# A change to a kernel

A Trainium2 kernel in raw Bass. Each change is traced through the code before it is run; then its result is given, and at the end why.

## The inputs

From the reference program:

~~~python
kernel_name = 'mk_gps_d2_gnn_r32_f79c3d'
~~~

The reference program's inputs, by name, type and shape:

~~~text
x: float32 [625, 256]
src: int32 [20000]
dst: int32 [20000]
L0_gnn_W: float32 [4, 256, 64]
L0_gnn_a_src: float32 [4, 64]
L0_gnn_a_dst: float32 [4, 64]
L0_mix_kln_weight: float32 [8, 1, 32]
L0_mix_kln_bias: float32 [8, 1, 32]
L0_mix_vln_weight: float32 [8, 1, 32]
L0_mix_vln_bias: float32 [8, 1, 32]
L0_ffn_Wr: float32 [256, 8]
L0_ffn_br: float32 [8]
L0_ffn_W1: float32 [8, 256, 256]
L0_ffn_b1: float32 [8, 256]
L0_ffn_g1: float32 [8, 256]
L0_ffn_be1: float32 [8, 256]
L0_ffn_m1: float32 [8, 256]
L0_ffn_v1: float32 [8, 256]
L0_ffn_W2: float32 [8, 256, 256]
L0_ffn_b2: float32 [8, 256]
L0_ffn_g2: float32 [8, 256]
L0_ffn_be2: float32 [8, 256]
L0_ffn_m2: float32 [8, 256]
L0_ffn_v2: float32 [8, 256]
L0_ffn_Wo: float32 [8, 256, 256]
L0_ffn_bo: float32 [8, 256]
L1_gnn_W1: float32 [256, 512]
L1_gnn_b1: float32 [512]
L1_gnn_W2: float32 [512, 512]
L1_gnn_b2: float32 [512]
L1_gnn_W3: float32 [512, 512]
L1_gnn_b3: float32 [512]
L1_gnn_Wfc: float32 [512, 256]
L1_gnn_bfc: float32 [256]
L1_mix_Wq: float32 [256, 8, 256]
L1_mix_bq: float32 [8, 256]
L1_mix_Wk: float32 [256, 8, 256]
L1_mix_bk: float32 [8, 256]
L1_mix_Wv: float32 [256, 8, 256]
L1_mix_bv: float32 [8, 256]
L1_mix_Wo: float32 [8, 256, 256]
L1_mix_bo: float32 [256]
L1_mix_proj: float32 [256, 256]
L1_mix_W1: float32 [256, 256]
L1_mix_bias1: float32 [256]
L1_mix_W2: float32 [256, 256]
L1_mix_bias2: float32 [256]
L1_mix_g1: float32 [256]
L1_mix_beta1: float32 [256]
L1_mix_g2: float32 [256]
L1_mix_beta2: float32 [256]
L1_ffn_router_w1: float32 [256, 128]
L1_ffn_router_b1: float32 [128]
L1_ffn_router_w2: float32 [128, 6]
L1_ffn_router_b2: float32 [6]
L1_ffn_expert_w1: float32 [6, 256, 256]
L1_ffn_expert_b1: float32 [6, 256]
L1_ffn_expert_w2: float32 [6, 256, 256]
L1_ffn_expert_b2: float32 [6, 256]
L1_ffn_expert_w3: float32 [6, 256, 256]
L1_ffn_expert_b3: float32 [6, 256]
~~~

## The kernel

This version passes the check below. Parts that the changes do not touch are left out, as marked.

~~~python
from contextlib import ExitStack
import numpy as np
import concourse.bass as bass
from concourse import mybir
F32 = mybir.dt.float32
F16 = mybir.dt.float16
F32R = mybir.dt.float32r
BF16 = mybir.dt.bfloat16
I32 = mybir.dt.int32
U16 = mybir.dt.uint16
ALU = mybir.AluOpType
ACT = mybir.ActivationFunctionType
AX = mybir.AxisListType
N = 625
R = 125
T = N // R
D = 256
P = 128
# ... lines 19 to 22 left out
EP = 125
CHUNKS = NE // EP
BANK = 512
LO = 313
# ... lines 27 to 29 left out
GROUP = 32
# ... lines 31 to 36 left out
TILE_PASSES = ((0, 0), (0, 1), (1, 0))
GH, GO = 4, 64
LEAK = 0.2
SPARE = 2
EARLY = 3
FAR = 1e30
BATCH_NORM = ("b", "g", "be", "m", "v")
E0 = 8
EXPERT_WEIGHTS = (("W1", "W2", "Wo"), ("expert_w1", "expert_w2", "expert_w3"))
WQ, WK, WV, WO = range(4)
MH, MO = 8, 32
class Own:
    def __init__(self, eng, sem):
        self.eng, self.sem, self.count = eng, sem, 0
    def add(self, instruction):
        self.count += 1
        instruction.then_inc(self.sem, 1)
    def settle(self):
        self.eng.wait_ge(self.sem, self.count)
# ... lines 56 to 58 left out
    def sb(self, name, shape, dt=F32):
        return self.ctx.enter_context(self.nc.sbuf_tensor(f"{self.part}_{name}", shape, dt))
# ... lines 61 to 64 left out
    def sem(self, name):
        return self.nc.alloc_semaphore(f"{self.part}_{name}")
def wait_for_room(eng, g):
    for sem, count in g.free:
# ... lines 69 to 75 left out
def rest(engine, parts, whole, at=()):
    hi, lo = parts
    at = at or slice(None)
    return engine.tensor_tensor(lo[at], whole[at], hi[at].bitcast(F32), ALU.subtract)
# ... lines 80 to 103 left out
def moments(nc, own, w, src):
    for t in range(T):
        tile_moments(nc, own, w, src, t)
    all_moments(nc, own, w)
def standardize(nc, own, w, nth, src, dst, done):
    own.eng.wait_ge(w.rstd_ready, nth + 1)
# ... lines 110 to 127 stand in the diff
def tile_standardize(nc, own, w, src, dst, t, rstd_ready, done):
    own.eng.wait_ge(rstd_ready, t + 1)
    nc.vector.tensor_scalar(dst[:, t, :], src[:, t, :], w.mv[:, t, 0:1], w.rstd[:, t:t + 1], ALU.subtract, ALU.mult).then_inc(done, 1)
def first_weights_high(act, nc, g, entry, whole):
    for m in range(3):
        nc.scalar.copy(g.w_parts[0][:, m], whole[m][:]).then_inc(entry.w_hi, 1)
# ... lines 134 to 142 left out
        mm = nc.tensor.transpose(g.rt[t - EARLY][:, k * R:(k + 1) * R], g.xn[:, t, k * P:(k + 1) * P], g.ident[0:R, 0:R])
# ... lines 144 to 151 left out
def split_late_high(act, nc, g, entry, t):
    act.wait_ge(entry.turned, t - EARLY + 2)
    to, src = late_columns(g, g.xT_parts[0], t)
    nc.scalar.copy(to, src).then_inc(entry.high, 1)
# ... lines 156 to 162 left out
    to, src = late_columns(g, g.xT, t)
# ... lines 164 to 170 left out
def split_late_low(dve, nc, g, entry, t):
    dve.wait_ge(entry.high, t - EARLY + 2)
    to, src = late_columns(g, g.xT_parts[1], t)
    nc.vector.tensor_tensor(to, src, late_columns(g, g.xT_parts[0], t)[0].bitcast(F32), ALU.subtract).then_inc(entry.low, 1)
# ... lines 175 to 183 left out
    mm = product(pe, nc, [(g.fm[f][:, half, 0:CH], at)], KB, lambda i, k: g.w_parts[i][:, 0, k, f * P:(f + 1) * P], lambda j, k: g.xT_parts[j][:, k],
                 left_low=(entry.w_lo, 1), right_low=(entry.low, tiles))
# ... lines 186 to 195 left out
def count_mix_and_attend(nc, inp, g):
    with ExitStack() as ctx:
# ... lines 198 to 204 left out
        dst_space, src_space = a.sb("dst_space", [EP, GROUP * (N + 1) // 2]), a.sb("src_space", [EP, GROUP * (LO + 1) // 2])
# ... lines 206 to 215 left out
        key, val = (work[:, i].rearrange("p (t d) -> p t d", t=T) for i in (3, 4))
# ... lines 217 to 242 stand in the diff
        consts, zeros = a.sem("consts"), a.sem("zeros")
        hot, src_hot, away_ready, split_edges, hot_used, counted, unloaded, decoded = (
            a.sem(n) for n in ("hot", "src_hot", "away_ready", "split_edges", "hot_used", "counted", "unloaded", "decoded"))
        vec = a.sem("vec")
        xn_ready, xt_mm, xt_ready, h_mm, h_ready = (a.sem(n) for n in ("xn_ready", "xt_mm", "xt_ready", "h_mm", "h_ready"))
        dev_ready, sq_ready, kv_in, kv_ready, kv_mm, kv_block, out_mm, base = (
            a.sem(n) for n in ("dev_ready", "sq_ready", "kv_in", "kv_ready", "kv_mm", "kv_block", "out_mm", "base"))
# ... lines 250 to 259 stand in the diff
        PARS = 2 * len(BATCH_NORM) * E0
# ... lines 261 to 263 left out
        def _(sp):
            sp.dma_start(dst_i[:], inp["dst"].rearrange("(p c) -> p c", p=EP)).then_inc(edges_in, 16)
# ... lines 266 to 285 left out
        def _(pool_eng):
            own = Own(pool_eng, pool)
            nc.gpsimd.iota(node_no[:], [[1, N + 1]], base=0, channel_multiplier=0,
                           allow_small_or_imprecise_dtypes=True).then_inc(consts, 1)
            nc.gpsimd.memset(g.ones[:], 1.0).then_inc(consts, 1)
# ... lines 291 to 301 stand in the diff
            nc.gpsimd.memset(g.h[:, :, :, GO:GO + 1], 1.0).then_inc(zeros, 1)
            for part in range(2):
# ... lines 304 to 310 stand in the diff
            own.add(nc.gpsimd.tensor_single_scalar(var[:], var[:], 1.0 / (MO - 1), ALU.mult))
            own.settle()
            own.add(nc.gpsimd.tensor_tensor(var[:], var[:], half[:], ALU.pow))
# ... lines 314 to 320 stand in the diff
            own.add(nc.gpsimd.tensor_tensor(bias, bias, mean_, ALU.subtract))
            own.settle()
            own.add(nc.gpsimd.tensor_tensor(var_, var_, exponent[:], ALU.pow))
            own.settle()
            own.add(nc.gpsimd.tensor_tensor(scale, scale, var_, ALU.mult))
            own.settle()
# ... lines 327 to 333 stand in the diff
            dve.wait_ge(edges_in, 32)
# ... lines 335 to 422 left out
            def last_counts(t):
                dve.wait_ge(unloaded, T * (GROUPS - 1) + t + 1)
                if t == 0:
                    dve.wait_ge(decoded, GROUPS - 1)
                    own.settle()
# ... lines 428 to 460 stand in the diff
                own.settle()
                nc.vector.tensor_tensor(agg[:, b], sums[:, :, 0:GO], den[:, b].unsqueeze(2).to_broadcast([R, GH, GO]), ALU.mult).then_inc(agg_made, 1)
                dve.wait_ge(agg_made, t + 1)
# ... lines 464 to 499 stand in the diff
                for body in bodies:
                    before = (body + group * BODIES - 1) * PER_BODY
                    act.wait_ge(src_hot, before + 1)
                    for n, j in enumerate(SCALAR_HOT):
                        c = body * UNROLL + (j + 1 + GROUP * group)
                        nc.scalar.activation(away[:, n], node_no[:, 0:LO + 1], ACT.Abs, bias=neg_column[:, c:c + 1]).then_inc(away_ready, 1)
                    for n, j in enumerate(SCALAR_HOT):
# ... lines 507 to 511 left out
                        nc.scalar.activation(hot_src[:, i, :], away[:, n], ACT.Relu,
                                             bias=field[:, c:c + 1], scale=neg_field[:, c:c + 1]).then_inc(src_hot, 1)
# ... lines 514 to 548 left out
            for k in range(KB):
                for b in range(P // MO):
                    q = slice(b * MO, (b + 1) * MO)
                    last = nc.scalar.mul(kv[q, k, q], aux[k][q, q], 1.0 / N)
            last.then_inc(kv_block, 1)
            source_hots(3, (2,))
# ... lines 555 to 616 stand in the diff
        def _(pe):
            def count(group, i, first=False, last=False):
                for t in range(T):
                    if first and group:
# ... lines 621 to 678 left out
            for t in range(T):
                if t == T - 1:
                    pe.wait_ge(score_copied, 1)
                for k in range(KB):
                    at = (t % 2) * D + k * P
# ... lines 684 to 699 stand in the diff
                    if t:
                        pe.wait_ge(used, GH * (t - 1) + h + 1)
# ... lines 702 to 734 stand in the diff
            pe.wait_ge(zeros, 6)
# ... lines 736 to 741 stand in the diff
                first_product(pe, nc, g, entry, 1, f)
class Shared:
    def __init__(self, a):
        self.ident, self.ones = a.sb("ident", [P, P]), a.sb("ones", [P, P])
        self.xn, self.x1 = a.sb("xn", [R, T, D]), a.sb("x1", [R, T, D])
# ... lines 747 to 751 left out
        self.aux = a.ps("aux", [P, BANK])
        self.all_edges = a.sb("edges", [P, T, NF])
        self.edges = self.all_edges[0:R]
        self.deg = a.sb("deg", [R, T])
        self.affine = a.sb("affine", [P, 2, len(BATCH_NORM), KB * E0])
        self.stats, self.mv = a.sb("stats", [R, T, 6]), a.sb("mv", [R, T, 2])
        self.rstd, self.minus_half = a.sb("rstd", [R, T]), a.sb("minus_half", [R, T])
        self.shift = a.sb("shift", [R, T])
        self.var_ready, self.rstd_ready = a.sem("var_ready"), a.sem("rstd_ready")
class Entry:
    def __init__(self, a, whole):
        self.xn, self.turned, self.high, self.low, self.whole, self.w_hi, self.w_lo, self.fm_done = (
            a.sem(n) for n in ("xn", "turned", "high", "low", "whole", "w_hi", "w_lo", "fm_done"))
# ... lines 765 to 768 left out
    g.score_src, g.score_dst = a.sb("score_src", [R, T, GH]), a.sb("score_dst", [R, T, GH])
def share_first_weights(g, a):
    g.first_w = [a.sb(f"w{m}", [P, KB, D]) for m in range(3)]
    g.first_w_in = a.sem("w_in")
# ... lines 773 to 776 left out
def share_heads(g, a, H, KD):
    g.head_raw = [a.sb(f"raw{m}", [P, KB, D]) for m in range(4)]
    g.proj = a.sb("proj", [P, KB, KD])
    g.hb = a.sb("hb", [H, 2, KD])
    g.bo = a.sb("bo", [R, D])
    g.wv_first, g.bv_row = a.sb("wv_first", [P, KD]), a.sb("bv_row", [1, KD])
# ... lines 783 to 788 stand in the diff
    g.wv_shifted, g.wv_biased = a.sem("wv_shifted"), a.sem("wv_biased")
    g.head_w_hi = [g.entries[1].w_hi if m == WK else a.sem(f"w_hi{m}") for m in range(4)]
    g.head_w_lo = [g.entries[1].w_lo if m == WK else a.sem(f"w_lo{m}") for m in range(4)]
    g.proj_mm, g.proj_hi, g.proj_lo, g.hb_mm, g.hb_ready = (a.sem(n) for n in ("proj_mm", "proj_hi", "proj_lo", "hb_mm", "hb_ready"))
def load_head_weights(sp, inp, g, h, m):
    if m == WO:
        src = inp["L1_mix_Wo"][bass.ds(h, 1)].rearrange("a (k p) d -> p (a k) d", p=P)
    else:
        src = inp["L1_mix_" + ("Wq", "Wk", "Wv")[m]][:, bass.ds(h, 1)].rearrange("(k p) a m -> p k (a m)", p=P)
    sp.dma_start(g.head_raw[m][:], src).then_inc(g.head_w_in[m], 16)
    if m == WV:
        first = inp["L1_mix_Wv"][0:1, bass.ds(h, 1)].rearrange("b a m -> b (a m)")
        sp.dma_start(g.wv_first[:], first.to_broadcast([P, first.shape[1]])).then_inc(g.head_w_in[m], 16)
        sp.dma_start(g.bv_row[:], inp["L1_mix_bv"][bass.ds(h, 1)]).then_inc(g.head_w_in[m], 16)
def shift_head_values(pool_eng, nc, g, h):
    pool_eng.wait_ge(g.head_w_in[WV], h * 48 + 48)
    raw = g.head_raw[WV]
# ... lines 806 to 820 left out
    g.xn_parts = a.parts("xn", [R, T, D])
    g.adj = a.parts("adj", [R, T, NF])
    g.att = a.sb("att", [R, T, D])
# ... lines 824 to 840 left out
def spare_matmuls(nc, g, bank, n):
    for _ in range(n):
        nc.tensor.matmul(bank[:, 0:P], g.ones[:], g.ones[:], start=True, stop=True)
def run_experts(nc, inp, g, layer, out=None):
    pre = f"L{layer}_ffn_"
    top2 = layer == 1
    W = [inp[pre + n] for n in EXPERT_WEIGHTS[layer]]
    E = W[0].shape[0]
    BEFORE = (E0 // 2 * 48 if top2 else 0, -48)
    PAIRS = E // 2
    BANKS = (T + 1) // 2
    with ExitStack() as ctx:
        a = Scope(nc, ctx, f"ffn{layer}")
        raw = [g.first_w, [a.sb(f"raw1_{m}", [P, KB, D]) for m in range(3)]]
# ... lines 855 to 862 left out
        big, sums, best, second = (a.sb(n, [R, T]) for n in ("big", "sums", "best", "second"))
# ... lines 864 to 866 left out
        fm, rt, aux = g.fm, g.rt, g.aux
        gate_in, w_in, second_in = g.gate_in[layer], [g.first_w_in, a.sem("w_in1")], g.second_w_in
        entry, after = g.entries[2 if top2 else 0], g.entries[1]
        order_ready, rh_mm, rh_ready, tile_var, tile_rstd = (a.sem(n) for n in ("order_ready", "rh_mm", "rh_ready", "tile_var", "tile_rstd"))
        logit_mm, shifted, exped, gt_mm, gt_ready = (
            a.sem(n) for n in ("logit_mm", "shifted", "exped", "gt_mm", "gt_ready"))
        fm_done, w_hi, w_lo = entry.fm_done, entry.w_hi, entry.w_lo
        fm_free, rt_done, rt_free, hid_hi, hid_lo = (a.sem(n) for n in ("fm_free", "rt_done", "rt_free", "hid_hi", "hid_lo"))
        vec, pool, stored = a.sem("vec"), a.sem("pool"), a.sem("stored")
# ... lines 876 to 881 left out
        def _(sp):
# ... lines 883 to 896 stand in the diff
                sp.wait_ge(g.dinv_out, 16)
                sp.dma_start(g.dinv_row[:, 0:N], spread(g.dinv_nodes.rearrange("t r -> (t r)"), R)).then_inc(g.dinv_in, 16)
            else:
                for t in range(T):
                    sp.wait_ge(rt_free, (E + 1) * BANKS + t + 1)
                    sp.dma_start(rows(out)[:, t], g.x1[:, t]).then_inc(stored, 16)
# ... lines 903 to 905 left out
        def _(pool_eng):
# ... lines 907 to 911 left out
            def split_weights(e, s, ms=range(3)):
                for m in ms:
                    pool_eng.wait_ge(w_hi, e * 3 + (m + 1))
                    rest(nc.gpsimd, w[s][m], raw[s][m]).then_inc(w_lo, 1)
# ... lines 916 to 923 left out
            if not top2:
                for t in range(T):
                    at = slice(t * R, (t + 1) * R)
                    nc.gpsimd.tensor_tensor(g.edges[:, t, at], g.edges[:, t, at], g.ident[0:R, 0:R], ALU.add)
                shift_head_values(pool_eng, nc, g, 0)
# ... lines 929 to 935 stand in the diff
            def split_weights(e, s, m, first=False):
                if not first:
                    dve.wait_ge(*((fm_done, e * 4 + (2 * m - 6)) if m < 2 else (rt_done, e * BANKS - BANKS)))
                if first:
                    dve.wait_ge(second_in[m], 32 if top2 else 16)
                else:
                    dve.wait_ge(w_in[s], (e - s) * 24 + (48 + BEFORE[s]))
                nc.vector.tensor_copy(w[s][m][0][:], raw[s][m][:]).then_inc(w_hi, 1)
# ... lines 944 to 1022 left out
            def add_last(t):
                dve.wait_ge(rt_done, E * BANKS + t + 1)
                dve.wait_ge(rt_free, (E + 1) * BANKS)
                nc.vector.scalar_tensor_tensor(g.x1[:, t], rt[t % BANKS][0:R, 0:D], gate[:, t, E - 1:E], g.x1[:, t],
# ... lines 1027 to 1040 stand in the diff
                    for b in range(1, BANKS):
                        add_output_bias(b)
                else:
                    add_expert(e)
                if more:
                    split_weights(e + 2, s, 2)
                if more:
                    hidden_rest(e + 1, 1)
                elif not last:
# ... lines 1050 to 1059 stand in the diff
            expert(E - 1, 1, more=False, last=True)
            if top2:
                for t in range(T):
                    add_last(t)
            else:
                dve.wait_ge(g.proj_hi, 1)
                nc.vector.tensor_tensor(projT[1], aux[:].rearrange("p (k m) -> p k m", k=KB), projT[0].bitcast(F32), ALU.subtract).then_inc(g.proj_lo, 1)
# ... lines 1067 to 1075 stand in the diff
                for k in range(KB):
                    act.wait_ge(fm_done, e * 4 + (2 * m + k + 1))
                    at = bass.ds(e + k * E, 1)
                    bias, scale = (par_col[:, m, at], 1.0) if top2 else (g.affine[:, m, 0, at], g.affine[:, m, 1, at])
                    for to, done in ((hid_parts[m][0], hid_hi), (hid[m], fm_free)):
                        nc.scalar.activation(halves(to[:, k]), fm[k][:, :, 0:CH], ACT.Relu,
                                             bias=bias, scale=scale).then_inc(done, 1)
# ... lines 1083 to 1116 left out
            if not top2:
                act.wait_ge(g.proj_mm, 1)
                nc.scalar.copy(projT[0], aux[:].rearrange("p (k m) -> p k m", k=KB)).then_inc(g.proj_hi, 1)
                def standard(t):
                    scalar_standardize(act, nc, g, g.x1, g.xn, t, tile_rstd, after.xn)
                standard(0)
                act.wait_ge(g.hb_mm, 1)
                nc.scalar.mul(g.hb_col[:].rearrange("p a k h -> p (a k h)"), fm[0][:, 1, HB_AT:HB_AT + 2 * KB * H], SCALE).then_inc(g.hb_ready, 1)
# ... lines 1125 to 1132 stand in the diff
            def hidden(e, m, s):
                src = xT_parts if m == 0 else hid_parts[0]
# ... lines 1135 to 1240 left out
def run_heads(nc, inp, g):
# ... lines 1242 to 1248 left out
    with ExitStack() as ctx:
        a = Scope(nc, ctx, "heads")
        raw, proj, hb, bo = g.head_raw, g.proj, g.hb, g.bo
# ... lines 1252 to 1269 left out
        rec = a.sb("rec", [R, T])
# ... lines 1271 to 1286 stand in the diff
            wait_for_room(sp, g)
            with sp.Fori(0, H - 1) as h:
                for m in (WK, WQ, WV, WO):
                    sp.wait_ge(w_lo[m], h + 1)
# ... lines 1291 to 1296 left out
        def _(pool_eng):
# ... lines 1298 to 1336 left out
        def _(dve):
            own = Own(dve, vec)
            def sum_squares(h, what):
# ... lines 1340 to 1342 left out
                if what:
                    dve.wait_ge(summed, h * 2 + 2)
                    nc.vector.tensor_copy(q_sum_parts[0][:], q_sum[:]).then_inc(q_sum_ready, 1)
                    dve.wait_ge(q_sum_ready, h * 2 + 1)
                    rest(nc.vector, q_sum_parts, q_sum).then_inc(q_sum_ready, 1)
# ... lines 1348 to 1350 left out
            def first_qk_low(what, f):
# ... lines 1352 to 1360 stand in the diff
            own.settle()
            own.add(nc.vector.tensor_copy(feature0[:], g.xn[:, :, 0:1]))
# ... lines 1363 to 1371 stand in the diff
            sum_squares(0, 1)
            def adjacency(t):
                dve.wait_ge(dinv_in, 16)
                tile = g.edges[:, bass.ds(t, 1)]
                nc.vector.scalar_tensor_tensor(tile, tile, g.deg[:, bass.ds(t, 1)], dinv_row[:].unsqueeze(1), ALU.mult, ALU.mult).then_inc(adj_ready, 1)
# ... lines 1377 to 1588 left out
def convolve(nc, inp, g, nth):
# ... lines 1590 to 1593 left out
    with ExitStack() as ctx:
# ... lines 1595 to 1600 left out
        raw = [None, raw_a[:], raw_a[:], raw_b[:]]
# ... lines 1602 to 1609 left out
        fm, rt, aux = g.fm, g.rt, g.aux
        ff_in, w_in, bias_in = a.sem("ff_in"), [a.sem(f"w_in{i}") for i in range(4)], a.sem("bias_in")
# ... lines 1612 to 1616 left out
        tile_var, tile_rstd = a.sem("tile_var"), a.sem("tile_rstd")
        entry, E = g.entries[2], inp["L1_ffn_expert_b1"].shape[0]
        par = g.all_edges[0:E, 2 * KB, 0:2 * D].rearrange("e (m d) -> e m d", m=2)
        par_in, par_mm, par_ready = a.sem("par_in"), a.sem("par_mm"), a.sem("par_ready")
# ... lines 1621 to 1647 left out
        def _(pool_eng):
# ... lines 1649 to 1651 left out
            for i in range(1, 4):
# ... lines 1653 to 1657 left out
                ins.then_inc(w_lo, 1)
                if i == 1:
                    deviation(nc, own, g, nth, 1e-6)
                if i == 2:
# ... lines 1662 to 1668 stand in the diff
            def agg_low(first, f):
                dve.wait_ge(agg_hi, (first if first < FF else first - KB) + f + 1)
                u = first + f
                nc.vector.tensor_tensor(halves(aggT[1][:, f]), fm[u % 2][:, :, 0:CH], halves(aggT[0][:, f].bitcast(F32)),
                                        ALU.subtract).then_inc(fm_free[u % 2], 1)
# ... lines 1674 to 1733 left out
            for t in range(T):
                v = 2 * T + t
# ... lines 1736 to 1742 stand in the diff
        @block.scalar
        def _(act):
            def weights_high(i):
                act.wait_ge(w_in[i], 16)
                nc.scalar.copy(wg[i][0][:], raw[i]).then_inc(w_hi, 1)
# ... lines 1748 to 1782 left out
            for f in range(HB):
# ... lines 1784 to 1787 left out
                for to, done in ((h3_whole[:, f % 2], h3_whole_ready), (h3T[0][:, f], fm_free[u % 2])):
                    nc.scalar.activation(halves(to), fm[u % 2][:, :, 0:CH], ACT.Relu, bias=bg3[:, f:f + 1]).then_inc(done, 1)
            def standard(t):
                scalar_standardize(act, nc, g, g.x1, g.xn, t, tile_rstd, entry.xn)
            for t in range(EARLY):
                standard(t)
# ... lines 1794 to 1800 stand in the diff
            for t in range(EARLY, T):
                whole_late(act, nc, g, entry, t)
        @block.tensor
        def _(pe):
# ... lines 1805 to 1929 left out
        g.par_col = Scope(nc, ctx, "first").sb("par_col", [P, 2, KB * E0])
# ... lines 1931 to 1934 left out
        g.entries = [Entry(Scope(nc, ctx, f"entry{i}"), whole) for i, whole in enumerate((True, False, True))]
# ... lines 1936 to 1960 left out
~~~

## The check

Each version is built for the chip and then run in the instruction-level simulator with its race detector on. The run must end, and the outputs must be finite and agree with the reference within bounds. A version can fail by a data race, a semaphore race, a deadlock, NaN or inf, wrong values, a read of memory that it has not written, or a refusal by the build. The simulator fills memory that was never written with NaN and refuses most reads of bytes that still belong to an earlier tile.

## Change 1, to the kernel above

~~~diff
--- before.py
+++ after.py
@@ -110,18 +110,23 @@
     for t in range(T):
         nc.vector.tensor_scalar(dst[:, t, :], src[:, t, :], w.mv[:, t, 0:1], w.rstd[:, t:t + 1],
                                 ALU.subtract, ALU.mult).then_inc(done, 1)
-def tile_variance(nc, own, w, src, t, done):
+def tile_variance(nc, own, w, src, t, eps, done):
     tile_moments(nc, own, w, src, t)
     own.settle()
-    nc.vector.bn_aggr(w.mv[:, t, :], w.stats[:, t, :]).then_inc(done, 1)
-def tile_deviations(nc, own, w, eps, var_ready, done):
-    for t in range(T):
+    own.add(nc.vector.bn_aggr(w.mv[:, t, :], w.stats[:, t, :]))
+    own.settle()
+    nc.vector.tensor_single_scalar(w.mv[:, t, 1:2], w.mv[:, t, 1:2], eps, ALU.add).then_inc(done, 1)
+def tile_deviations(nc, own, w, var_ready, done):
+    for t in range(T - 1):
         own.eng.wait_ge(var_ready, t + 1)
-        own.add(nc.gpsimd.tensor_single_scalar(w.rstd[:, t:t + 1], w.mv[:, t, 1:2], eps, ALU.add))
-        own.settle()
-        own.add(nc.gpsimd.tensor_tensor(w.rstd[:, t:t + 1], w.rstd[:, t:t + 1], w.minus_half[:, t:t + 1], ALU.pow))
+        own.add(nc.gpsimd.tensor_tensor(w.rstd[:, t:t + 1], w.mv[:, t, 1:2], w.minus_half[:, t:t + 1], ALU.pow))
         own.settle()
         nc.gpsimd.tensor_scalar(w.shift[:, t:t + 1], w.mv[:, t, 0:1], w.rstd[:, t:t + 1], -1.0, ALU.mult, ALU.mult).then_inc(done, 1)
+    own.eng.wait_ge(var_ready, T)
+    nc.gpsimd.tensor_tensor(w.rstd[:, T - 1:T], w.mv[:, T - 1, 1:2], w.minus_half[:, T - 1:T], ALU.pow).then_inc(done, 1)
+def last_standardize(dve, nc, own, w, src, dst, rstd_ready, done):
+    dve.wait_ge(done, T - 1)
+    tile_standardize(nc, own, w, src, dst, T - 1, rstd_ready, done)
 def scalar_standardize(act, nc, w, src, dst, t, rstd_ready, done):
     act.wait_ge(rstd_ready, t + 1)
     nc.scalar.activation(dst[:, t, :], src[:, t, :], ACT.Identity, bias=w.shift[:, t:t + 1], scale=w.rstd[:, t:t + 1]).then_inc(done, 1)
@@ -217,26 +222,22 @@
         mean = a.sb("mean", [R, T, MH])
         var, half = a.sb("var", [R, T, MH]), a.sb("half", [R, T, MH])
         kv = a.sb("kv", [P, KB, P])
-        level3 = a.sb("level3", [R, GH, N])
+        level2 = a.sb("level2", [R, GH, N])
         par = a.sb("par", [2 * len(BATCH_NORM) * E0, D])
         src_rows = a.sb("src_rows", [R, GH, N])
         scoreT = a.sb("scoreT", [T, GH, R])
         dst_leak, nearest = a.sb("dst_leak", [R, T, GH]), a.sb("nearest", [R, T, GH])
-        far = a.sb("far", [R, 1])
         den = a.sb("den", [R, 2, GH])
         exponent = a.sb("exponent", [P, 2, KB * E0])
         source_scores = nc.dram_tensor("source_scores", (GH, T, R), F32, kind="Internal").ap()
         work_flat = work[:].rearrange("p a d -> p (a d)")
-        spare = [x[:].rearrange("p t d -> p (t d)") for x in (g.x, g.xn)]
         level = [[work_flat[:, (b * GH + h) * N:(b * GH + h + 1) * N] for h in range(GH)] for b in range(2)]
-        level.append([spare[h // 2][:, h % 2 * N:(h % 2 + 1) * N] for h in range(GH)])
-        level.append([level3[:, h] for h in range(GH)])
+        level.append([level2[:, h] for h in range(GH)])
         weightT = src_space[:, 0:2 * T * GH * R].rearrange("p (b h s j) -> p b h s j", b=2, h=GH, s=T)
-        mask = dst_space[:, 0:2 * N].rearrange("p (b n) -> p b n", b=2)
-        TURNED = 2 * T * (R + 1)
-        edgesT = dst_space[:, 2 * N:2 * N + TURNED].rearrange("p (b s j) -> p b s j", b=2, s=T)
-        agg = dst_space[:, 2 * N + TURNED:2 * N + TURNED + 2 * D].rearrange("p (b h o) -> p b h o", b=2, h=GH)
-        turner, out_edges = a.sb("turner", [R, R + 1]), a.sb("out_edges", [R, T, T])
+        logs = dst_space[:, 0:T * N].rearrange("p (t n) -> p t n", t=T)
+        agg = dst_space[:, T * N:T * N + 2 * D].rearrange("p (b h o) -> p b h o", b=2, h=GH)
+        late_level = dst_space[:, T * N + 2 * D:T * N + 2 * D + 2 * GH * N].rearrange("p (t h n) -> p t h n", t=2, h=GH)
+        level += [[late_level[:, t, h] for h in range(GH)] for t in range(2)]
         cnt = [g.fm[0][:, 0], g.fm[0][:, 1], g.fm[1][:, 0], g.fm[1][:, 1], g.rt[0][:]]
         aux = [g.rt[1][:], g.rt[2][:], g.aux[:]]
         x_in, edges_in, gat_in, mix_in = (a.sem(n) for n in ("x_in", "edges_in", "gat_in", "mix_in"))
@@ -250,10 +251,10 @@
         pool = a.sem("pool")
         score_ready, score_mm, score_copied, score_out = (a.sem(n) for n in ("score_ready", "score_mm", "score_copied", "score_out"))
         rows_in = [a.sem(f"rows_in{h}") for h in range(GH)]
-        leaked, scaled, edges_ready, mask_ready, edges_mm, edges_turned, maxed, weighted, turned, tails_mm, tails, used, agg_mm, agg_made = (
-            a.sem(n) for n in ("leaked", "scaled", "edges_ready", "mask_ready", "edges_mm", "edges_turned", "maxed", "weighted",
+        leaked, scaled, edges_ready, logs_ready, late_used, maxed, weighted, turned, tails_mm, tails, used, agg_mm, agg_made = (
+            a.sem(n) for n in ("leaked", "scaled", "edges_ready", "logs_ready", "late_used", "maxed", "weighted",
                                "turned", "tails_mm", "tails", "used", "agg_mm", "agg_made"))
-        par_in, par_mm, out_counted = a.sem("par_in"), a.sem("par_mm"), a.sem("out_counted")
+        par_in, par_mm, deg_mm, deg_made = (a.sem(n) for n in ("par_in", "par_mm", "deg_mm", "deg_made"))
         tile_var, tile_rstd = a.sem("tile_var"), a.sem("tile_rstd")
         entry = g.entries[0]
         AGG_END = GH * (GO + 1)
@@ -291,11 +292,6 @@
             pool_eng.wait_ge(consts, 2)
             nc.gpsimd.affine_select(out=g.ident[:], in_=g.ones[:], compare_op=ALU.is_equal, fill=0.0, base=0,
                                     pattern=[[-1, P]], channel_multiplier=1).then_inc(consts, 1)
-            own.add(nc.gpsimd.memset(turner[:], 1.0))
-            own.settle()
-            own.add(nc.gpsimd.affine_select(out=turner[:, 0:R], in_=g.ones[0:R, 0:R], compare_op=ALU.is_equal, fill=0.0, base=0,
-                                            pattern=[[-1, R]], channel_multiplier=1))
-            own.settle()
             nc.gpsimd.memset(kv[:], 0.0).then_inc(zeros, 1)
             nc.gpsimd.memset(g.xT[:, :, N:NF], 0.0).then_inc(zeros, 1)
             nc.gpsimd.memset(g.edges[:, :, N:NF], 0.0).then_inc(zeros, 1)
@@ -304,7 +300,6 @@
                 nc.gpsimd.memset(g.xT_parts[part][:, :, N:NF].bitcast(F32), 0.0).then_inc(zeros, 1)
             own.add(nc.gpsimd.memset(g.minus_half[:], -0.5))
             own.add(nc.gpsimd.memset(half[:], 0.5))
-            own.add(nc.gpsimd.memset(far[:], FAR))
             own.add(nc.gpsimd.memset(exponent[:], -0.5))
             deviation(nc, own, g, 0, 1e-5)
             pool_eng.wait_ge(sq_ready, 1)
@@ -314,7 +309,7 @@
             own.settle()
             nc.gpsimd.tensor_single_scalar(var[:], var[:], 1e-5, ALU.add).then_inc(dev_ready, 1)
             pool_eng.wait_ge(score_ready, 2)
-            nc.gpsimd.tensor_single_scalar(dst_leak[:], g.score_dst[:], -LEAK, ALU.mult).then_inc(leaked, 1)
+            nc.gpsimd.tensor_single_scalar(dst_leak[:], g.score_dst[:], LEAK, ALU.mult).then_inc(leaked, 1)
             pool_eng.wait_ge(xt_ready, 1)
             bias, scale, shift, mean_, var_ = (g.affine[:, :, i] for i in range(len(BATCH_NORM)))
             own.add(nc.gpsimd.tensor_single_scalar(var_, var_, 1e-3, ALU.add))
@@ -327,7 +322,7 @@
             own.add(nc.gpsimd.tensor_tensor(bias, bias, scale, ALU.mult))
             own.settle()
             nc.gpsimd.tensor_tensor(bias, bias, shift, ALU.add)
-            tile_deviations(nc, own, g, 1e-5, tile_var, tile_rstd)
+            tile_deviations(nc, own, g, tile_var, tile_rstd)
         @block.vector
         def _(dve):
             own = Own(dve, vec)
@@ -428,33 +423,31 @@
                 first, second = g.edges[:, t, 0:LO], g.edges[:, t, LO:N]
                 own.add(nc.vector.scalar_tensor_tensor(first, low[:, t], 1 / WIDEN, first, ALU.mult, ALU.add))
                 nc.vector.tensor_tensor(second, second, high[:, t, 0:HI], ALU.add).then_inc(edges_ready, 1)
-            def negated_scores(t):
-                nth = (0, 1, 3, 2, 4).index(t)
+            def leaky_scores(t):
                 for h in range(GH):
                     if t == 0:
                         dve.wait_ge(rows_in[h], 16)
-                    dve.wait_ge(scaled, GH * nth + h + 1)
-                    to = level[t % 4][h]
-                    own.add(nc.vector.scalar_tensor_tensor(to, src_rows[:, h], g.score_dst[:, t, h:h + 1], to, ALU.subtract, ALU.min))
+                    dve.wait_ge(scaled, GH * t + h + 1)
+                    to = level[t][h]
+                    own.add(nc.vector.scalar_tensor_tensor(to, src_rows[:, h], g.score_dst[:, t, h:h + 1], to, ALU.add, ALU.max))
             def maxima(t):
-                dve.wait_ge(mask_ready, t + 1)
+                dve.wait_ge(logs_ready, t + 1)
                 own.settle()
                 for h in range(GH):
-                    to = level[t % 4][h]
-                    nc.vector.tensor_tensor_reduce(to, to, mask[:, t % 2], 1.0, FAR, ALU.add, ALU.min, nearest[:, t, h:h + 1]).then_inc(maxed, 1)
-            def weigh(t):
-                dve.wait_ge(edges_turned, t + 1)
+                    to = level[t][h]
+                    nc.vector.tensor_tensor_reduce(to, to, logs[:, t], -1.0, FAR, ALU.add, ALU.min, nearest[:, t, h:h + 1]).then_inc(maxed, 1)
+            def last_weights():
+                t = T - 1
+                dve.wait_ge(agg_mm, t - 1)
                 for h in range(GH):
                     dve.wait_ge(turned, GH * t + h + 1)
-                    nc.vector.tensor_tensor(weightT[:, t % 2, h, 0:4], cnt[h][0:R, 0:4 * R].rearrange("p (s j) -> p s j", s=4),
-                                            edgesT[:, t % 2, 0:4, 0:R], ALU.mult).then_inc(used, 1)
+                    nc.vector.tensor_copy(weightT[:, t % 2, h, 0:4], cnt[h][0:R, 0:4 * R].rearrange("p (s j) -> p s j", s=4)).then_inc(late_used, 1)
                 dve.wait_ge(tails_mm, t + 1)
-                nc.vector.tensor_tensor(weightT[:, t % 2, :, 4], cnt[4][0:R, 0:GH * R].rearrange("p (h j) -> p h j", h=GH),
-                                        edgesT[:, t % 2, 4:5, 0:R].to_broadcast([R, GH, R]), ALU.mult).then_inc(tails, 1)
+                nc.vector.tensor_copy(weightT[:, t % 2, :, 4], cnt[4][0:R, 0:GH * R].rearrange("p (h j) -> p h j", h=GH)).then_inc(tails, 1)
             def finish(t):
                 dve.wait_ge(agg_mm, t + 1)
                 b = t % 2
-                sums = (aux[0] if t < T - 1 else aux[2])[0:R, 0:AGG_END].rearrange("p (h o) -> p h o", h=GH)
+                sums = aux[t % 2 * 2][0:R, 0:AGG_END].rearrange("p (h o) -> p h o", h=GH)
                 own.add(nc.vector.tensor_single_scalar(den[:, b], sums[:, :, GO], 1e-9, ALU.max))
                 own.settle()
                 own.add(nc.vector.reciprocal(den[:, b], den[:, b]))
@@ -464,36 +457,29 @@
                 to = g.x1[:, t]
                 own.add(nc.vector.scalar_tensor_tensor(to, agg[:, b].rearrange("p h o -> p (h o)"), 0.0, to, ALU.max, ALU.add))
                 own.settle()
-                tile_variance(nc, own, g, g.x1, t, tile_var)
+                tile_variance(nc, own, g, g.x1, t, 1e-5, tile_var)
             def standard(t):
-                dve.wait_ge(tails_mm, 3)
                 tile_standardize(nc, own, g, g.x1, g.xn, t, tile_rstd, entry.xn)
-            for t in (0, 1, 3):
-                negated_scores(t)
-            last_counts(0)
-            last_counts(1)
-            negated_scores(2)
+            leaky_scores(0)
+            leaky_scores(1)
             for t in range(T):
+                last_counts(t)
+            maxima(0)
+            maxima(1)
+            for t in range(2, T):
+                leaky_scores(t)
                 maxima(t)
-                if t + 2 < T:
-                    last_counts(t + 2)
-                if t >= 1:
-                    weigh(t - 1)
-                if t >= 2:
-                    finish(t - 2)
-                if t == 3:
-                    negated_scores(t + 1)
-                    standard(t - 3)
-                    standard(t - 2)
-            weigh(T - 1)
+                finish(t - 2)
+            standard(0)
+            last_weights()
+            standard(1)
             finish(T - 2)
             split_early_low(dve, nc, g, entry)
             first_weight_low(dve, nc.vector, g, entry, g.first_w, 0)
-            dve.wait_ge(out_counted, T)
-            nc.vector.tensor_reduce(g.deg[:], out_edges[:].rearrange("p t s -> p s t"), AX.X, ALU.add)
             finish(T - 1)
-            for t in range(EARLY, T):
-                split_late_low(dve, nc, g, entry, t)
+            split_late_low(dve, nc, g, entry, EARLY)
+            last_standardize(dve, nc, own, g, g.x1, g.xn, tile_rstd, entry.xn)
+            split_late_low(dve, nc, g, entry, T - 1)
         @block.scalar
         def _(act):
             def source_hots(group, bodies=range(BODIES)):
@@ -555,62 +541,56 @@
             source_hots(4, (0, 1))
             unload(3)
             act.wait_ge(score_mm, 1)
-            nc.scalar.mul(scoreT[:].rearrange("t h r -> t (h r)"), aux[2][0:T, 0:GH * R], -1.0).then_inc(score_copied, 1)
+            nc.scalar.mul(scoreT[:].rearrange("t h r -> t (h r)"), aux[2][0:T, 0:GH * R], 1.0).then_inc(score_copied, 1)
             source_hots(4, (2,))
             def levels(t):
-                if t >= 4:
-                    act.wait_ge(tails_mm, t - 3)
                 for h in range(GH):
                     if t == 0:
                         act.wait_ge(rows_in[h], 16)
-                    nc.scalar.activation(level[t % 4][h], src_rows[:, h], ACT.Identity, bias=dst_leak[:, t, h:h + 1],
+                    nc.scalar.activation(level[t][h], src_rows[:, h], ACT.Identity, bias=dst_leak[:, t, h:h + 1],
                                          scale=LEAK).then_inc(scaled, 1)
-            def no_edge(t):
+            def log_counts(t):
                 act.wait_ge(edges_ready, t + 1)
-                if t >= 2:
-                    act.wait_ge(maxed, GH * (t - 1))
-                nc.scalar.activation(mask[:, t % 2], g.edges[:, t, 0:N], ACT.Relu, bias=far[:], scale=-FAR).then_inc(mask_ready, 1)
-            def turn_edges(t):
-                act.wait_ge(edges_mm, t + 1)
-                if t >= 2:
-                    act.wait_ge(tails, t - 1)
-                nc.scalar.copy(edgesT[:, t % 2, 0:4], aux[2][0:R, 0:4 * (R + 1)].rearrange("p (s j) -> p s j", s=4))
-                nc.scalar.copy(edgesT[:, t % 2, 4], aux[1][0:R, 0:R + 1]).then_inc(edges_turned, 1)
-                act.wait_ge(edges_turned, t + 1)
-                nc.scalar.copy(out_edges[:, t], edgesT[:, t % 2, :, R]).then_inc(out_counted, 1)
+                nc.scalar.activation(logs[:, t], g.edges[:, t, 0:N], ACT.Ln).then_inc(logs_ready, 1)
             def exponentials(t):
                 for h in range(GH):
                     act.wait_ge(maxed, GH * t + h + 1)
-                    to = level[t % 4][h]
+                    to = level[t][h]
                     nc.scalar.activation(to, to, ACT.Exp, bias=nearest[:, t, h:h + 1], scale=-1.0).then_inc(weighted, 1)
+            def weights(t):
+                if t >= 2:
+                    act.wait_ge(agg_mm, t - 1)
+                for h in range(GH):
+                    act.wait_ge(turned, GH * t + h + 1)
+                    nc.scalar.copy(weightT[:, t % 2, h, 0:4], cnt[h][0:R, 0:4 * R].rearrange("p (s j) -> p s j", s=4)).then_inc(used, 1)
+                act.wait_ge(tails_mm, t + 1)
+                nc.scalar.copy(weightT[:, t % 2, :, 4], cnt[4][0:R, 0:GH * R].rearrange("p (h j) -> p h j", h=GH)).then_inc(tails, 1)
+            nc.scalar.activation(den[0:R, 0, 0:1], g.ones[0:R, 0:1], ACT.Ln)
             act.wait_ge(leaked, 1)
-            for t in (0, 1, 3):
+            for t in range(3):
                 levels(t)
             unload(4)
-            act.wait_ge(base, 1)
-            levels(2)
-            no_edge(0)
             for t in range(T):
+                log_counts(t)
+            for t in range(T - 1):
+                exponentials(t)
                 if t == 0:
-                    no_edge(1)
-                exponentials(t)
-                turn_edges(t)
-                if 1 <= t < T - 1:
-                    no_edge(t + 1)
-                    if t == 2:
-                        levels(t + 2)
+                    act.wait_ge(deg_mm, 1)
+                    nc.scalar.copy(g.deg[:], aux[1][0:R, 0:T]).then_inc(deg_made, 1)
+                if t < 2:
+                    levels(t + 3)
+                weights(t)
+            exponentials(T - 1)
             act.wait_ge(g.first_w_in, 48)
             first_weights_high(act, nc, g, entry, g.first_w)
             def standard(t):
-                act.wait_ge(tails_mm, 3)
                 scalar_standardize(act, nc, g, g.x1, g.xn, t, tile_rstd, entry.xn)
             standard(EARLY - 1)
             split_early_high(act, nc, g, entry)
             standard(EARLY)
             whole_early(act, nc, g, entry)
-            split_late_high(act, nc, g, entry, EARLY)
-            standard(T - 1)
-            split_late_high(act, nc, g, entry, T - 1)
+            for t in range(EARLY, T):
+                split_late_high(act, nc, g, entry, t)
             for t in range(EARLY, T):
                 whole_late(act, nc, g, entry, t)
         @block.tensor
@@ -684,16 +664,13 @@
                     mm = nc.tensor.matmul(aux[t // 2][0:R, at:at + P], g.xT[:, k, t * R:(t + 1) * R], kv[:, k], start=True, stop=True)
                 mm.then_inc(out_mm, 1)
             count_group(4)
-            def edges_to_sources(t):
-                pe.wait_ge(edges_ready, t + 1)
-                if t:
-                    pe.wait_ge(edges_turned, t)
-                    for _ in range(SPARE):
-                        nc.tensor.matmul(aux[1][0:R, BANK - P:BANK], g.ones[0:R, 0:R], g.ones[0:R, :], start=True, stop=True)
+            def degrees():
+                pe.wait_ge(edges_ready, T)
                 for s in range(T):
-                    to = aux[2][0:R, s * (R + 1):(s + 1) * (R + 1)] if s < 4 else aux[1][0:R, 0:R + 1]
-                    mm = nc.tensor.matmul(to, g.edges[:, t, s * R:(s + 1) * R], turner[:], start=True, stop=True)
-                mm.then_inc(edges_mm, 1)
+                    for t in range(T):
+                        mm = nc.tensor.matmul(aux[1][0:R, s:s + 1], g.edges[:, t, s * R:(s + 1) * R], g.ones[0:R, 0:1],
+                                              start=t == 0, stop=t == T - 1)
+                mm.then_inc(deg_mm, 1)
             def weights_to_sources(t):
                 for h in range(GH):
                     pe.wait_ge(weighted, GH * t + h + 1)
@@ -702,33 +679,36 @@
                     else:
                         pe.wait_ge(unloaded, T * (GROUPS - 1) + h + 1)
                     for s in range(4):
-                        mm = nc.tensor.transpose(cnt[h][0:R, s * R:(s + 1) * R], level[t % 4][h][:, s * R:(s + 1) * R], g.ident[0:R, 0:R])
+                        mm = nc.tensor.transpose(cnt[h][0:R, s * R:(s + 1) * R], level[t][h][:, s * R:(s + 1) * R], g.ident[0:R, 0:R])
                     mm.then_inc(turned, 1)
                 if t:
                     pe.wait_ge(tails, t)
                 else:
                     pe.wait_ge(unloaded, T * GROUPS)
                 for h in range(GH):
-                    mm = nc.tensor.transpose(cnt[4][0:R, h * R:(h + 1) * R], level[t % 4][h][:, 4 * R:N], g.ident[0:R, 0:R])
+                    mm = nc.tensor.transpose(cnt[4][0:R, h * R:(h + 1) * R], level[t][h][:, 4 * R:N], g.ident[0:R, 0:R])
                 mm.then_inc(tails_mm, 1)
             def aggregate(t):
-                if t == T - 1:
-                    pe.wait_ge(edges_turned, T)
-                elif t:
-                    pe.wait_ge(agg_made, t)
+                if t >= 2:
+                    pe.wait_ge(agg_made, t - 1)
                 pe.wait_ge(tails, t + 1)
-                to = aux[0] if t < T - 1 else aux[2]
+                to = aux[t % 2 * 2]
                 for h in range(GH):
                     for s in range(T):
                         mm = nc.tensor.matmul(to[0:R, h * (GO + 1):(h + 1) * (GO + 1)], weightT[:, t % 2, h, s], g.h[:, s, h, :],
                                               start=s == 0, stop=s == T - 1)
                 mm.then_inc(agg_mm, 1)
+            pe.wait_ge(base, 1)
+            spare_matmuls(nc, g, aux[1][:, BANK - P:BANK], 18)
+            degrees()
             for t in range(T):
-                edges_to_sources(t)
+                if t:
+                    pe.wait_ge(deg_made, 1)
+                    spare_matmuls(nc, g, aux[1][:, BANK - P:BANK], SPARE)
                 weights_to_sources(t)
                 if t:
                     aggregate(t - 1)
-            pe.wait_ge(used, GH * T)
+            pe.wait_ge(late_used, GH)
             turn_early(pe, nc, g, entry)
             aggregate(T - 1)
             turn_late(pe, nc, g, entry, T - 2)
@@ -736,6 +716,7 @@
             for f in range(KB):
                 first_product(pe, nc, g, entry, 0, f)
             pe.wait_ge(agg_made, T - 1)
+            spare_matmuls(nc, g, aux[1], 8)
             turn_late(pe, nc, g, entry, T - 1)
             spare_matmuls(nc, g, aux[1], 2)
             for f in range(KB):
@@ -783,6 +764,7 @@
     g.hb_col = a.sb("hb_col", [P, 2, KB, H])
     g.dinv_row = a.sb("dinv_row", [R, NF])
     g.dinv_nodes = a.nc.dram_tensor("dinv_nodes", (T, R), F32, kind="Internal").ap()
+    g.out_free = a.sem("out_free")
     g.dinv_made, g.dinv_out, g.dinv_in = (a.sem(n) for n in ("dinv_made", "dinv_out", "dinv_in"))
     g.proj_in, g.bias_in, g.head_w_in = a.sem("proj_in"), a.sem("bias_in"), [a.sem(f"w_in{m}") for m in range(4)]
     g.head_wgt = [None, None, *(a.parts(f"w{m}", [P, KB, D]) for m in (WV, WO))]
@@ -883,14 +865,17 @@
             wait_for_room(sp, g)
             for m in range(3):
                 sp.dma_start(raw[1][m][:], W[m][1].rearrange("(k p) h -> p k h", p=P)).then_inc(second_in[m], 16)
+            def load_next(i, s):
+                for m in range(3):
+                    sp.wait_ge(w_lo, i * 6 + (3 * s + m + 1))
+                    sp.dma_start(raw[s][m][:], W[m][bass.ds(i * 2 + (2 + s), 1)].rearrange("e (k p) h -> p (e k) h", p=P)).then_inc(w_in[s], 16)
+            load_next(0, 0)
             if not top2:
-                sp.wait_ge(second_in[2], 16)
                 load_heads(sp, inp, g)
-            with sp.Fori(0, PAIRS - 1) as i:
+            load_next(0, 1)
+            with sp.Fori(1, PAIRS - 1) as i:
                 for s in range(2):
-                    for m in range(3):
-                        sp.wait_ge(w_lo, i * 6 + (3 * s + m + 1))
-                        sp.dma_start(raw[s][m][:], W[m][bass.ds(i * 2 + (2 + s), 1)].rearrange("e (k p) h -> p (e k) h", p=P)).then_inc(w_in[s], 16)
+                    load_next(i, s)
             if not top2:
                 sp.wait_ge(g.dinv_made, 1)
                 sp.dma_start(g.dinv_nodes.rearrange("t r -> r t"), g.deg[:], allow_slow_non_contiguous=True).then_inc(g.dinv_out, 16)
@@ -929,7 +914,7 @@
                 for m in (WV, WO, WK, WQ):
                     pool_eng.wait_ge(g.head_w_hi[m], 1)
                     rest(nc.gpsimd, head_wgt[m], g.head_raw[m]).then_inc(g.head_w_lo[m], 1)
-                tile_deviations(nc, own, g, 1e-5, tile_var, tile_rstd)
+                tile_deviations(nc, own, g, tile_var, tile_rstd)
         @block.vector
         def _(dve):
             own = Own(dve, vec)
@@ -1027,14 +1012,16 @@
                                                ALU.mult, ALU.add).then_inc(rt_free, 1)
             def last_variance(t):
                 dve.wait_ge(rt_free, (E + 1) * BANKS + t + 1)
-                tile_variance(nc, own, g, g.x1, t, tile_var)
-            def expert(e, s, more=True, last=False, between=None):
-                if more:
+                tile_variance(nc, own, g, g.x1, t, 1e-5, tile_var)
+            def expert(e, s, more=True, last=False, first=False, between=None):
+                if more and not first:
                     split_weights(e + 2, s, 0)
                 if not last:
                     hidden_rest(e + 1, 0)
                 if between:
                     between()
+                if first:
+                    split_weights(e + 2, s, 0)
                 if more:
                     split_weights(e + 2, s, 1)
                 if last:
@@ -1050,10 +1037,9 @@
                     hidden_rest(e + 1, 1, (0,))
                     add_output_bias(0)
                     hidden_rest(e + 1, 1, (1,))
-            if top2:
-                expert(0, 0, between=best_two)
-                expert(1, 1)
-            with dve.Fori(1 if top2 else 0, PAIRS - 1) as i:
+            expert(0, 0, first=True, between=best_two if top2 else None)
+            expert(1, 1)
+            with dve.Fori(1, PAIRS - 1) as i:
                 expert(i * 2, 0)
                 expert(i * 2 + 1, 1)
             expert(E - 2, 0, more=False)
@@ -1067,9 +1053,20 @@
                 for t in range(T):
                     add_last(t)
                     last_variance(t)
+                dve.wait_ge(g.bias_in, 48)
+                dve.wait_ge(after.xn, EARLY)
+                for t in range(EARLY):
+                    nc.vector.tensor_tensor(g.att[:, t], g.xn[:, t], g.bo[:], ALU.add).then_inc(g.out_free, 1)
+                last_standardize(dve, nc, own, g, g.x1, g.xn, tile_rstd, after.xn)
                 split_early_low(dve, nc, g, after)
                 for t in range(EARLY, T):
                     split_late_low(dve, nc, g, after, t)
+                own.add(nc.vector.tensor_copy(g.xn_parts[0][:], g.xn[:]))
+                own.settle()
+                own.add(rest(nc.vector, g.xn_parts, g.xn))
+                own.settle()
+                for t in range(EARLY, T):
+                    nc.vector.tensor_tensor(g.att[:, t], g.xn[:, t], g.bo[:], ALU.add).then_inc(g.out_free, 1)
         @block.scalar
         def _(act):
             def unload(e, m):
@@ -1125,8 +1122,8 @@
                 for t in range(1, EARLY):
                     standard(t)
                 split_early_high(act, nc, g, after)
+                standard(EARLY)
                 for t in range(EARLY, T):
-                    standard(t)
                     split_late_high(act, nc, g, after, t)
         @block.tensor
         def _(pe):
@@ -1271,16 +1268,16 @@
         dinv_row, dinv_in = g.dinv_row, g.dinv_in
         fm, rt, aux = g.fm, g.rt, g.aux
         proj_in, bias_in, w_in = g.proj_in, g.bias_in, g.head_w_in
-        w_hi, w_lo, entry = g.head_w_hi, g.head_w_lo, g.entries[1]
+        w_hi, w_lo, entry, out_free = g.head_w_hi, g.head_w_lo, g.entries[1], g.out_free
         wv_shifted = g.wv_shifted
         fm_done = entry.fm_done
         (consts, fm_free, squared, qk_lo,
          summed, aux_done, sqk_ready, uk_done, uk_exp, pk_ready, pq_ready, px_done, px_hi, px_lo, kvt_done,
-         kvt_hi, kvt_lo, z_ready, q_sum_ready, kvo_done, kvo_hi, kvo_lo, out_done, out_free, rec_ready, vec, pool,
+         kvt_hi, kvt_lo, z_ready, q_sum_ready, kvo_done, kvo_hi, kvo_lo, out_done, rec_ready, vec, pool,
          adj_ready, adj_hi, adj_lo, agg_mm, agg_hi, restored) = (a.sem(n) for n in (
              "consts", "fm_free", "squared", "qk_lo", "summed", "aux_done", "sqk_ready", "uk_done", "uk_exp",
              "pk_ready", "pq_ready", "px_done", "px_hi", "px_lo", "kvt_done", "kvt_hi", "kvt_lo", "z_ready", "q_sum_ready", "kvo_done", "kvo_hi",
-             "kvo_lo", "out_done", "out_free", "rec_ready", "vec", "pool", "adj_ready", "adj_hi", "adj_lo", "agg_mm", "agg_hi", "restored"))
+             "kvo_lo", "out_done", "rec_ready", "vec", "pool", "adj_ready", "adj_hi", "adj_lo", "agg_mm", "agg_hi", "restored"))
         block = g.block
         @block.sync
         def _(sp):
@@ -1352,9 +1349,6 @@
                 dve.wait_ge(fm_free, 2 * what + f + 1)
                 parts, whole = ((kT_parts, kT), (qT_parts, qT))[what]
                 rest(nc.vector, parts, whole, (slice(None), f)).then_inc(qk_lo, 1)
-            own.add(nc.vector.tensor_copy(g.xn_parts[0][:], g.xn[:]))
-            own.settle()
-            own.add(rest(nc.vector, g.xn_parts, g.xn))
             first_qk_low(0, 0)
             first_qk_low(0, 1)
             sum_squares(0, 0)
@@ -1363,9 +1357,6 @@
             own.add(nc.vector.memset(g.xn_parts[0][:, :, 0:1].bitcast(F32), 1.0))
             own.add(nc.vector.memset(g.xn_parts[1][:, :, 0:1].bitcast(F32), 0.0))
             own.settle()
-            dve.wait_ge(bias_in, 48)
-            for t in range(T):
-                nc.vector.tensor_tensor(g.att[:, t], g.xn[:, t], bo[:], ALU.add).then_inc(out_free, 1)
             key_bias(0)
             first_qk_low(1, 0)
             first_qk_low(1, 1)
@@ -1662,7 +1653,7 @@
                     for m in range(3):
                         first_weight_low(pool_eng, nc.gpsimd, g, entry, g.first_w, m)
             deviation(nc, own, g, nth + 1, 1e-6)
-            tile_deviations(nc, own, g, 1e-5, tile_var, tile_rstd)
+            tile_deviations(nc, own, g, tile_var, tile_rstd)
         @block.vector
         def _(dve):
             own = Own(dve, vec)
@@ -1736,7 +1727,8 @@
                 dve.wait_ge(row_mm, v + 1)
                 nc.vector.tensor_tensor(g.x1[:, t], g.x1[:, t], rt[v % 3][0:R, 0:D], ALU.add).then_inc(row_added, 1)
                 dve.wait_ge(row_added, v + 1)
-                tile_variance(nc, own, g, g.x1, t, tile_var)
+                tile_variance(nc, own, g, g.x1, t, 1e-5, tile_var)
+            last_standardize(dve, nc, own, g, g.x1, g.xn, tile_rstd, entry.xn)
             split_early_low(dve, nc, g, entry)
             for t in range(EARLY, T):
                 split_late_low(dve, nc, g, entry, t)
@@ -1794,7 +1786,6 @@
             split_early_high(act, nc, g, entry)
             standard(EARLY)
             split_late_high(act, nc, g, entry, EARLY)
-            standard(T - 1)
             act.wait_ge(row_lo, 2 * T + HB)
             whole_early(act, nc, g, entry)
             split_late_high(act, nc, g, entry, T - 1)
~~~

### Trace

1. The diff, hunk by hunk.
 - `tile_variance` adds eps into `mv[:, t, 1:2]`. `tile_deviations` drops the shift for tile T-1. `last_standardize` is new and runs on Vector.
 - The GAT buffers change: `level2` replaces `level3`, and `logs`, `agg` and `late_level` lie in `dst_space`. `turner`, `out_edges` and `far` go.
 - Semaphores `logs_ready`, `late_used`, `deg_mm` and `deg_made` are added. `dst_leak` and `scoreT` change sign.
 - DVE: `leaky_scores`, `maxima`, `last_weights`, and a new order. ACT: `log_counts`, `weights`, the degree copy. PE: `degrees`, and sums in `aux[t % 2 * 2]`.
 - Experts: SP and DVE peel the first pair, and `g.att`, `xn_parts` and `out_free` work moves in from `run_heads`. `convolve` uses `last_standardize`.

2. Signs. ACT writes `LEAK*src + LEAK*dst`, then DVE takes `(src + dst) max to`, which is leaky ReLU. `maxima` scales the sum by -1.0, so `to = -(l + ln c)`, and `nearest` is the minimum starting from FAR. Exp with scale -1.0 gives `exp(nearest + l + ln c)`, a softmax weight that already includes the multiplicity c. Dropping the product with `edgesT` is therefore consistent.

3. Does a zero count break this? Ln of 0 is presumably -inf, so `to` is +inf. The minimum ignores it, and an empty row yields FAR = 1e30. Exp then sees -inf, and the Trainium skill's ScalarE page gives exp(-Inf) = 0. No inf minus inf forms, and transposes only see results after Exp. The values are right. The skill does not say what Ln returns at 0, and an infinity held in `logs` stays a risk if intermediates must be finite.

4. Space. `dst_space` has 32*626/2 = 10016 columns. `logs` takes 3125, `agg` 512, `late_level` 5000: 8637, and none overlap. `logs` is written after `unload(4)` on ACT, which follows the last count of every bank; `levels(3)` and `levels(4)` come later still. `level[0]`, `level[1]` keep their old columns, and `level2` is its own allocation, so the dropped `base` and `tails_mm` waits no longer protect anything in `g.x` or `g.xn`.

5. `weightT`. ACT fills slots for t = 0..3; `if t >= 2: act.wait_ge(agg_mm, t - 1)` frees the slot of t-2. For t = 4 DVE waits `agg_mm >= 3`, so aggregate(2) has left slot 0. PE's `used` waits end at 16 = 4 tiles of 4 by ACT. `tails` reaches 4 on ACT; DVE's fifth increment follows `tails_mm >= 5`, which PE emits only after waiting `tails >= 4`. aggregate(t-1) follows weights_to_sources(t), which waited for all four `used`; the last waits `late_used >= 4` and `tails >= 5`. Closed.

6. Deadlock in the new GAT order. After maxima(0) and (1), ACT does exponentials(0), the degree copy, levels(3), weights(0). PE's degrees need `edges_ready >= 5`, given before maxima. DVE finish(0) needs agg_mm 1, hence weighted(1) and tails 1: both available. leaky(4) needs scaled 20, given after exponentials(1). finish(2) needs agg_mm 3, hence weighted(3), and maxima(3) is done. last_weights needs turned 20, hence exponentials(4), after weights(3), which needs agg_mm 2. It advances.

7. Banks. aux[0] takes sums for t = 0, 2, 4 and aux[2] for 1, 3. aggregate(4) waits agg_made 3, so finish(2) has read aux[0]; aggregate(3) waits 2, so finish(1) has read aux[2]. `degrees` runs five complete groups one after another in aux[1], so each `start` clears bits of finished columns only. ACT's read is ordered by `deg_mm`, and PE returns to the bank after `deg_made`. turn_late(4) writes rt[1] = aux[0], while finish(4) reads it and PE waits only agg_made 4. But tile 4 of `xn` comes from last_standardize, downstream of finish(4), so the transpose's necessary wait covers it.

8. `entry.xn` in the GAT. Increments are D0, D1 on DVE, A2, A3 on ACT, D4. Could A2 precede D0? Yes: finish(2) now comes before standard(0). A3 needs tile_var 4, from finish(3), behind D1 in the DVE queue. So a count of 3 can only be D0, D1, A2, and 4 adds A3; D4 waits for 4. A wait for 2 could be met by A2 in place of D1. The waits of `turn_early` are left out; its single `turned` increment (late tiles use `t - EARLY + 2`) fits one wait for EARLY. Unsettled beyond that.

9. `shift` for tile 4 is gone. ACT standardizes tiles 0..3 only in experts and `convolve`, and 2..3 in the GAT. `last_standardize` uses `mv` and `rstd`. The in-place eps follows a settle after `bn_aggr`, and Pool waits for the increment. Pool's pow reads the same partitions' `mv`. Closed.

10. Waiting `done >= 4` on DVE before split_early_low: ACT's split_early_high needs only `turned`, then standard(3) runs. No cycle in `convolve` or experts.

11. Expert peel. For e = 2, s = 0 in layer 0, DVE waits w_in 2*24+48 = 96, two rounds of 48, the second of which load_next(0, 0) supplies after w_lo 1..3. hidden_rest(1, 0) uses expert 1's earlier weights, so putting it before split_weights(2, 0, 0) stalls nothing shown.

12. Moved heads work. `g.att` for t < 3 follows after.xn >= 3 and bias_in 48. The copy of all `xn` reads DVE's own tile 4; split_late_low(4) waited high 3, which depends on PE's turn of that tile, so it has landed. Two settles order the parts. In `run_heads` the memsets of column 0 keep their settle before `key_bias(0)`, so key products depending on that bias still follow them, though `out_free` no longer does. `run_heads` wrote `xn_parts` at its very start without a room wait.

13. `g.deg` has moved to ACT; PE waits `deg_made`, and later stages follow PE through `turned` and `xn`. The den warm-up write by ACT precedes finish(0) through `weighted`.

14. Weighing: no certain fault appears. The riskiest access is the `xn` ordering of step 8, closed for a wait of 3 by A3 standing behind D1; next is the infinity of step 3, closed by exp(-Inf) = 0. The forecast is a pass, with some risk from intermediate infinities.

Verdict before the run: it passes the check (chance of passing: 68 in 100).

### Result

The version produced NaN or inf.

~~~text
NonfiniteError: dt.float32@g_edges_set:[[3140, 125], [1, 625]]_acted has 70036 nonfinite elements, 89.64608%
~~~

## Trying a fix

Step 3 named the risk: in `log_counts`, Ln meets zero counts. `g_edges_set`, 125 by 625, is one tile's `g.edges[:, t, 0:N]`; its 70036 nonfinite results are the node pairs without an edge. Nonfinite intermediates are refused, so `logs` must be finite while empty rows still weigh nothing.

~~~diff
--- before.py
+++ after.py
@@ -228,4 +228,5 @@
         scoreT = a.sb("scoreT", [T, GH, R])
         dst_leak, nearest = a.sb("dst_leak", [R, T, GH]), a.sb("nearest", [R, T, GH])
+        tiny = a.sb("tiny", [R, 1])
         den = a.sb("den", [R, 2, GH])
         exponent = a.sb("exponent", [P, 2, KB * E0])
@@ -301,4 +302,5 @@
             own.add(nc.gpsimd.memset(g.minus_half[:], -0.5))
             own.add(nc.gpsimd.memset(half[:], 0.5))
+            own.add(nc.gpsimd.memset(tiny[:], 1e-30))
             own.add(nc.gpsimd.memset(exponent[:], -0.5))
             deviation(nc, own, g, 0, 1e-5)
@@ -436,5 +438,5 @@
                 for h in range(GH):
                     to = level[t][h]
-                    nc.vector.tensor_tensor_reduce(to, to, logs[:, t], -1.0, FAR, ALU.add, ALU.min, nearest[:, t, h:h + 1]).then_inc(maxed, 1)
+                    nc.vector.tensor_tensor_reduce(to, to, logs[:, t], -1.0, 0.0, ALU.add, ALU.min, nearest[:, t, h:h + 1]).then_inc(maxed, 1)
             def last_weights():
                 t = T - 1
@@ -552,5 +554,5 @@
             def log_counts(t):
                 act.wait_ge(edges_ready, t + 1)
-                nc.scalar.activation(logs[:, t], g.edges[:, t, 0:N], ACT.Ln).then_inc(logs_ready, 1)
+                nc.scalar.activation(logs[:, t], g.edges[:, t, 0:N], ACT.Ln, bias=tiny[:]).then_inc(logs_ready, 1)
             def exponentials(t):
                 for h in range(GH):
~~~

A bias of 1e-30 vanishes beside any count of 1 or more and makes an absent edge about -69. Starting the minimum at 0.0 keeps an empty row's weights near exp(-69), small beside the 1e-9 floor, and cancels in other rows' division. Moderate scores are assumed. The Pool write reaches ACT through `leaked`, at one column of space. The remaining risk is a hidden fault in the new order, such as step 8's counts. Chance of passing: 77 in 100.

The patched version passed the check.

The run confirms that finite `logs` clear the message and that the results stay within bounds; the patched version was not run on a chip. It cures the fault and keeps the new order. It gives up the exact zero: an absent edge weighs about exp(-69) times exp of its score, lowered by the row's maximum where that is positive. The minimum started at 0.0 leaves a row unshifted when every score plus logarithm of its count is negative, so very negative scores could bring its sum down to the 1e-9 floor. Both lean on moderate scores. No run tested the 0.0 alone.

## Why change 1 failed

The check lists NaN or inf as a failure, and the message shows that this covers an instruction's own result, not only the outputs. Before the change, `no_edge` used `ACT.Relu, bias=far[:], scale=-FAR`: 1e30 at count 0, 0 from count 1, finite at every count.

A chip need not be harmed. If Ln(0) is -inf there, the weights come out 0, since the Trainium skill's ScalarE page gives exp(-Inf) = 0. What a chip returns for Ln at 0 was not run.

The trace in hindsight. Step 3 reached the right line and let it go. It kept the infinity in `logs` as a risk "if intermediates must be finite", but judged by the final weights. Step 14 then called it "closed by exp(-Inf) = 0", which assumes that the check looks only at the end. The printed lines settle the input: the old `no_edge` mask existed to give a large value at count 0, so zeros in `g.edges` were expected, and the new activation had no bias to lift them.

The arithmetic of step 3 was otherwise sound: no inf minus inf forms, and an empty row meets FAR. Step 14's "no certain fault" was false, since the order of events plays no part in this one. It also ranked the `xn` ordering above it. For that ordering step 8 left a wait of 2 open; the patched version leaves those lines unchanged and passes.

To carry over. When an instruction can yield an infinity for an input that occurs, as a logarithm of a zero count can, check its own output under the check's rule. A later instruction that makes the value finite again, as Exp does here, does not close the question.
